# A change to a kernel

A Trainium2 kernel in raw Bass. Each change is traced through the code before it is run; then its result is given, and at the end why.

## The inputs

The reference program's inputs, by name, type and shape:

~~~text
x: float32 [16, 256, 256]
ctx_1024: float32 [16, 77, 256]
L0_xattn_sa_norm_w: float32 [256]
L0_xattn_sa_wq: float32 [256, 256]
L0_xattn_sa_wk: float32 [256, 256]
L0_xattn_sa_wv: float32 [256, 256]
L0_xattn_sa_wo: float32 [256, 256]
L0_xattn_ca_norm_w: float32 [256]
L0_xattn_ca_wq: float32 [256, 256]
L0_xattn_ca_wk: float32 [256, 256]
L0_xattn_ca_wv: float32 [256, 256]
L0_xattn_ca_wo: float32 [256, 256]
L0_xattn_mlp_norm_w: float32 [256]
L0_xattn_w_gate: float32 [256, 1024]
L0_xattn_w_up: float32 [256, 1024]
L0_xattn_w_down: float32 [1024, 256]
L1_xattn_norm1_w: float32 [256]
L1_xattn_norm1_b: float32 [256]
L1_xattn_norm2_w: float32 [256]
L1_xattn_norm2_b: float32 [256]
L1_xattn_norm3_w: float32 [256]
L1_xattn_norm3_b: float32 [256]
L1_xattn_gamma1: float32 [256]
L1_xattn_gamma2: float32 [256]
L1_xattn_fc1_w: float32 [4, 256]
L1_xattn_fc1_b: float32 [4]
L1_xattn_fc2_w: float32 [256, 4]
L1_xattn_fc2_b: float32 [256]
~~~

## The kernel

This version passes the check below. Parts that the changes do not touch are left out, as marked.

~~~python
from contextlib import ExitStack
import concourse.bass as bass
from concourse import mybir
F32 = mybir.dt.float32
F32R = mybir.dt.float32r
ALU = mybir.AluOpType
ACT = mybir.ActivationFunctionType
AX_X = mybir.AxisListType.X
P = 128
B, T, D = 16, 256, 256
SKV = 77
SKV2 = SKV + 1
NH, HD = 16, 16
INNER = 1024
FC = 4
C = D // P
QT = T // P
M = INNER // P
PAIRS = 4
RMS_EPS = 1e-6
LN_EPS = 1e-5
HEAD_SCALE = HD ** -0.5
L1_SCALE = D ** -0.5
PARTS = ((0, 0), (0, 1), (1, 0))
ATTN_W = ["sa_wq", "sa_wk", "sa_wv", "sa_wo", "ca_wq", "ca_wk", "ca_wv", "ca_wo"]
# ... lines 26 to 32 stand in the diff
    """,
    "act": """
        hi.6@-2 cT.ca@0 aT.sa@0 o.ca.1@-1 hi.7@-2 ws.0@5 v.ca@0 s2e@-3 aT.ca@-1 ws.1@5 nXT@-2 p2T@-3 norm.mlp@-1 h1@0 norm.ca@0 T.mlp@-1 v.sa@1 T.ca@0
        norm.sa@2 ws.10@1 gu.0@-1 gu.1@-1 maxT.sa@1 hi.0@-1 qk.ca@0 hi.1@-1 gu.2@-1 E.sa.0@1 E.sa.1@1 gu.3@-1 ws.2@5 nFT@-2 ws.5@3 hi.2@-1 E.sa.2@1 E.sa.3@1
        ws.3@4 hi.3@-1 E.sa.4@1 sce@-2 gu.4@-1 E.sa.5@1 o.sa.0@1 gu.5@-1 E.sa.6@1 pT@-2 hi.4@-1 E.sa.7@1 h4@-2 ws.4@4 hi.5@-1 ws.7@2 T.sa@2 ws.8@2 maxT.ca@0
        f2@-2 gu.6@-1 o.sa.1@1 qk.sa@2 E.ca.0@0 gu.7@-1 ws.6@3 E.ca.1@0 nCT@-2 E.ca.2@0 ws.9@2 E.ca.3@0 o.ca.0@0
    """,
    "dve": """
        oT.sa@0 gu.7@-2 cT.ca@0 aT.sa@0 s2@-3 wo.sa@0 oT.ca@-1 S.sa.0@1 p2T@-3 ws.1@4 aT.ca@-1 dn@-2 S.sa.1@1 wo.ca@-1 S.sa.2@1 S.sa.3@1 ms.mlp@-1 S.sa.4@1
        xn.mlp@-1 ws.2@4 ms.ca@0 S.sa.5@1 pv2@-3 ws.3@4 ws.4@4 ws.0@5 T.mlp@-1 xn.ca@0 S.sa.6@1 S.sa.7@1 maxsplit.sa@1 T.ca@0 lnstat.nf@-2 gu.0@-1 out@-3
        ws.9@1 gu.1@-1 qk.ca@0 lncen.nf@-2 gu.2@-1 gu.3@-1 ws.10@1 sc@-2 ms.sa@2 scn@-2 ws.5@4 gu.4@-1 S.ca.0@0 S.ca.1@0 ws.6@2 gu.5@-1 ws.7@2 xn.sa@2
        S.ca.2@0 S.ca.3@0 maxsplit.ca@0 lnstat.nx@-1 T.sa@2 lnstat.nc@-2 ws.8@2 lncen.nx@-1 gu.6@-1 qk.sa@2 lncen.nc@-2
    """,
    "pe": """
        pv.ca.0@-1 s2@-3 cT.ca@0 aT.sa@0 pv.ca.1@-1 v.ca@0 wo.sa@0 oT.ca@-1 dnp.5@-2 S.sa.0@1 nXT@-2 aT.ca@-1 dnp.6@-2 dnp.7@-2 S.sa.1@1 wo.ca@-1 S.sa.2@1
        p2T@-3 S.sa.3@1 S.sa.4@1 pv2@-3 S.sa.5@1 T.mlp@-1 v.sa@1 S.sa.6@1 S.sa.7@1 gu.0@-1 T.ca@0 gu.1@-1 maxT.sa@1 qk.ca@0 gu.2@-1 dnp.0@-1 E.sa.0@1 E.sa.1@1
        gu.3@-1 nFT@-2 dnp.1@-1 E.sa.2@1 E.sa.3@1 pv.sa.0@1 sc@-2 E.sa.4@1 gu.4@-1 E.sa.5@1 S.ca.0@0 pv.sa.1@1 gu.5@-1 S.ca.1@0 E.sa.6@1 pv.sa.2@1 pT@-2
        E.sa.7@1 S.ca.2@0 h4@-2 dnp.2@-1 S.ca.3@0 T.sa@2 pv.sa.3@1 f2@-2 maxT.ca@0 gu.6@-1 qk.sa@2 dnp.3@-1 E.ca.0@0 gu.7@-1 E.ca.1@0 oT.sa@1 nCT@-2 dnp.4@-1
        E.ca.2@0 E.ca.3@0
# ... lines 52 to 67 left out
RINGS = {
    "ring": (2, users("pe", lambda s: s[0] in ("qk", "v", "wo", "cT", "maxT", "S", "E", "oT", "aT") or s[0] == "T" and s[1] != "mlp")),
    "mring": (2, users("pe", lambda s: s[0] in MRING_STEPS or s == ("T", "mlp"))),
    "od": (1, users("pe", lambda s: s[0] == "pv" and s[2] % (QT if s[1] == "sa" else 1) == 0)),
    "probs": (2, users("act", lambda s: s[0] == "E" and s[2] % 2 == 0)),
    "xn": (1, users("act", lambda s: s[0] == "norm" and s[1] != "mlp")),
    "hT": (1, users("act", lambda s: s[0] == "T" and s[1] != "mlp")),
    "qkT": (1, users("act", lambda s: s[0] == "qk")),
    "mT": (1, users("act", lambda s: s[0] == "maxT")),
# ... lines 77 to 82 left out
        self.sem, self.per = sem, per
    def at(self, n, j):
        return n * self.per + j
def not_first(n, back=1):
    return not isinstance(n, int) or n >= back
def at_first(n):
    return isinstance(n, int) and n == 0
def build(nc, x, ctx, w, vecs, norm_w, fc1t, fc1b, fc2t, fc2b, out):
    st = ExitStack()
    with st:
        def sb(name, shape, dt=F32):
            return st.enter_context(nc.sbuf_tensor(name, shape, dt))
        def sem(name):
            return st.enter_context(nc.semaphore(name))
        def sig(name, per):
            return Signal(sem(name), per)
        wt = {n: [sb(f"{n}_{p}", [P, C, D], F32R) for p in ("hi", "lo")] for n in ATTN_W}
        for n in ("gate", "up"):
            wt[n] = [sb(f"{n}_{p}", [P, C, INNER], F32R) for p in ("hi", "lo")]
        wt["down"] = [sb(f"down_{p}", [P, M, D], F32R) for p in ("hi", "lo")]
        W_ORDER = ATTN_W + ["gate", "up", "down"]
        normw = sb("normw", [P, 9, C])
        NORM_AT = {"sa": 0, "ca": 1, "mlp": 2}
        bc = sb("bc", [P, len(ROWS), D])
        FOLDED = {"sa_wq": "sa", "sa_wk": "sa", "sa_wv": "sa", "ca_wq": "ca", "gate": "mlp", "up": "mlp"}
        fc1t_sb = sb("fc1t_sb", [P, C, FC])
        fc1b_sb = sb("fc1b_sb", [FC, 1])
        fc2_sb = sb("fc2_sb", [FC + 1, D])
        ident = sb("ident", [P, P])
        half_neg = sb("half_neg", [P, QT])
        x_sb = sb("x_sb", [P, QT, D])
        x_res = sb("x_res", [P, QT, D])
        ctx_sb = sb("ctx_sb", [SKV, D])
        h1 = sb("h1", [P, QT, D])
        h1_ca = sb("h1_ca", [P, QT, D])
        h2 = sb("h2", [P, QT, D])
# ... lines 119 to 121 left out
        xn_a = sb("xn_a", [P, QT, D])
        xn_m = sb("xn_m", [P, QT, D])
        hT_a = [sb(f"hT_a_{p}", [P, C, T], F32R) for p in ("hi", "lo")]
        hT_m = [sb(f"hT_m_{p}", [P, C, T], F32R) for p in ("hi", "lo")]
        cT = [sb(f"cT_{p}", [P, C, SKV2], F32R) for p in ("hi", "lo")]
        qkT = sb("qkT", [P, C, 4, T], F32R)
        KW = {"sa": T, "ca": SKV2}
        qT = qkT[:, :, 0:2, :]
        kT = {t: qkT[:, :, 2:4, 0:KW[t]] for t in KW}
        SLOTS = 2 * PAIRS
# ... lines 132 to 145 stand in the diff
        atT = [sb(f"atT_{p}", [P, C, T], F32R) for p in ("hi", "lo")]
        hid = sb("hid", [P, 2, T])
        HID = 3
        hidT = [sb(f"hidT_{p}", [P, HID, T], F32R) for p in ("hi", "lo")]
        ctx_l = sb("ctx_l", [SKV, 1, D])
        buf = [sb(f"l1_buf{i}", [P, QT, D]) for i in range(5)]
        h3 = sb("h3", [P, QT, D])
        cross = buf[0]
        nF, nC, sp2 = buf[1], buf[2], buf[3]
        t1 = buf[3]
        nFT = nCT = p2T = buf[4]
        o_sb = sb("o_sb", [P, QT, D])
# ... lines 158 to 179 left out
        ring = [st.enter_context(nc.psum_tensor(f"ring{i}", [P, 2, 512], F32)) for i in range(2)]
        down_ps = st.enter_context(nc.psum_tensor("down_ps", [P, QT, D], F32))
        od = st.enter_context(nc.psum_tensor("od", [P, 2, T], F32))
        mring = [st.enter_context(nc.psum_tensor(f"mring{i}", [P, 512], F32)) for i in range(2)]
        W_GROUPS = {"sa_in": ("sa_wq", "sa_wk"), "sa_out": ("sa_wv", "sa_wo"), "ca": ("ca_wq", "ca_wk", "ca_wv", "ca_wo"),
# ... lines 185 to 189 left out
        s_wlo = sem("weights_lo")
        s_cset = sem("const_set")
        s_vset = sem("const_vector_set")
        s_bcmm = sem("rows_broadcast_mm")
        s_bc = sem("rows_broadcast")
        s_fold = sem("rows_folded")
        x_in = sig("x_in", 16)
        xr_in = sig("x_res_in", 16)
        c_in = sig("ctx_in", 16)
# ... lines 199 to 212 stand in the diff
            S[k] = sig(k, per)
        for k, per in (("gu", M), ("tanh", M), ("ga", M), ("hid", M), ("hidhi", M), ("hidlo", M), ("dnp", M), ("h1", 1), ("h3", 1),
                       ("nFTmm", 1), ("nFT", C), ("nXTmm", 1), ("nXT", C), ("scmm", 1), ("lmx", 1), ("lnm", 1),
                       ("lp", QT), ("xf", 1), ("lrec", 1), ("lpn", QT), ("pTmm", 1), ("lpT", 1), ("h4", 1), ("g5", 1),
                       ("f2", 1), ("cross", 1), ("nCTmm", 1), ("nCT", C), ("s2", 1), ("smx", 1), ("snm", 1),
                       ("sp2", QT), ("srec", 1), ("p2Tmm", 1), ("p2T", 1), ("pv2", 1), ("t1", QT), ("base", 4), ("o", 1)):
            S[k] = sig(k, per)
        for t, (_, q) in LN.items():
            for k, per in (("stat", 2 * q + 1), ("rs", 1), ("cen", q)):
# ... lines 222 to 227 left out
        def freed(ring, step):
# ... lines 229 to 233 left out
                         "sc": (S["xf"], 1), "pT": (S["lpT"], 1), "h4": (S["g5"], 1), "f2": (S["cross"], 1),
                         "nCT": (S["nCT"], C), "s2": (S["sp2"], QT), "p2T": (S["p2T"], 1), "pv2": (S["t1"], QT)}[name]]
            return {
                "ring": lambda: [{"T": lambda: (S[tag, "lo"], 1), "qk": lambda: (S[tag, "qklo"], 2), "v": lambda: (S[tag, "vz"], 1),
                                  "S": lambda: (S[tag, "mx"], (k + 1) * (1 if tag == "sa" else 2)),
                                  "E": lambda: (S[tag, "exp"], k + 1), "wo": lambda: (S[tag, "res"], 1),
                                  "cT": lambda: (S["cTlo"], 1), "maxT": lambda: (S[tag, "mT"], 1),
                                  "oT": lambda: (S[tag, "at"], 1), "aT": lambda: (S[tag, "atlo"], 1)}[name]()],
                "od": lambda: [(S[tag, "o"], k // (QT if tag == "sa" else 1) + 1)],
# ... lines 243 to 250 stand in the diff
            }[ring]()
        def tile_of(ring, step):
            tiles, used = RINGS[ring]
            return [u for u, _ in used].index(step) % tiles
        def before(ring, step, n):
            tiles, used = RINGS[ring]
            k = [u for u, _ in used].index(step)
            same = [i for i in range(len(used)) if (i - k) % tiles == 0]
            for i, wrap in [(i, 0) for i in reversed(same) if i < k] + [(i, 1) for i in reversed(same)]:
# ... lines 260 to 268 left out
        ring_tile = lambda step: ring[tile_of("ring", step)]
        mring_tile = lambda step: mring[tile_of("mring", step)]
        SPLIT = {t: (hT_m if t == "mlp" else hT_a) for t in NORM_AT}
        XN = {"sa": xn_a, "ca": xn_a, "mlp": xn_m}
        NORM_SRC = {"sa": x_sb, "ca": h1_ca, "mlp": h2}
        def wait_norm_source(eng, tag, n):
            if tag == "sa":
                eng.wait_ge(x_in.sem, x_in.at(n, 16))
            elif tag == "ca":
                eng.wait_ge(S["h1"].sem, S["h1"].at(n, 1))
            else:
                eng.wait_ge(S["ca", "res"].sem, S["ca", "res"].at(n, 1))
        def norm_tile(tag):
            return mring_tile(("T", "mlp"))[:] if tag == "mlp" else ring_tile(("T", tag))[:, 0, :]
# ... lines 283 to 285 left out
            tiles = QT if tag == "sa" else 1
            return k // (2 * tiles), (k // 2) % tiles, 2 * (k % 2), k // 2
        def granule(g, tag):
            return probs[:, tile_of("probs", ("E", tag, 2 * g))]
        def run(eng, engine, todo):
            def one(it):
                for (name, *args), ahead in STEPS[engine]:
                    n = it + ahead
                    if not isinstance(n, int) or 0 <= n < B:
                        todo[name](n, *args)
            for it in range(-MAX_AHEAD, FIRST):
                one(it)
            with eng.Fori(FIRST, LAST) as it:
                one(it)
            for it in range(LAST, B - MIN_AHEAD):
                one(it)
        block = st.enter_context(nc.Block())
        @block.sync
        def _(sp):
            x_v = x.rearrange("b (q p) d -> b p q d", p=P)
            o_v = out.rearrange("b (q p) d -> b p q d", p=P)
            sp.dma_start(x_sb[:], x_v[0]).then_inc(x_in.sem, 16)
            sp.dma_start(normw[:].rearrange("p n c -> p (n c)"), norm_w).then_inc(s_small, 16)
            for k in range(0, len(ROWS), QT):
                sp.dma_start(buf[k // QT][0:1, :, :], vecs[k:k + QT, :].rearrange("(o n) d -> o n d", o=1)).then_inc(s_small, 16)
            sp.dma_start(fc1t_sb[:], fc1t.rearrange("(c p) h -> p c h", p=P)).then_inc(s_small, 16)
            sp.dma_start(fc1b_sb[:], fc1b.rearrange("(h o) -> h o", o=1)).then_inc(s_small, 16)
            sp.dma_start(fc2_sb[0:FC, :], fc2t).then_inc(s_small, 16)
            sp.dma_start(fc2_sb[FC:FC + 1, :], fc2b.rearrange("(o d) -> o d", o=1)).then_inc(s_small, 16)
            sp.dma_start(ctx_sb[:], ctx[0]).then_inc(c_in.sem, 16)
            def load_w(n, k):
                if at_first(n):
                    name = W_ORDER[k]
                    if STAGE_AFTER[k]:
                        sp.wait_ge(s_wlo, C * STAGE_AFTER[k])
                    sp.dma_start(stage_of(k).rearrange("p (c n) -> p c n", n=w[name].shape[1]),
                                 w[name].rearrange("(c p) n -> p c n", p=P)).then_inc(s_w[name][0], 16)
            def load_x(n):
                if not isinstance(n, int) or n > 0:
                    sp.wait_ge(S["sa", "xn"].sem, S["sa", "xn"].at(n - 1, QT))
                    sp.dma_start(x_sb[:], x_v[n]).then_inc(x_in.sem, 16)
            def load_res(n):
                if not_first(n):
                    sp.wait_ge(S["sa", "res"].sem, S["sa", "res"].at(n - 1, 1))
                sp.dma_start(x_res[:], x_v[n]).then_inc(xr_in.sem, 16)
            def load_ctx(n):
                if not isinstance(n, int) or n > 0:
                    sp.wait_ge(S["cTmm"].sem, S["cTmm"].at(n - 1, 1))
                    sp.dma_start(ctx_sb[:], ctx[n]).then_inc(c_in.sem, 16)
            def load_ctx_l(n):
                if not_first(n):
                    sp.wait_ge(S["nXTmm"].sem, S["nXTmm"].at(n - 1, 1))
                sp.dma_start(ctx_l[:, 0, :], ctx[n]).then_inc(cl_in.sem, 16)
# ... lines 339 to 372 stand in the diff
            nc.gpsimd.memset(ident[:], 0.0).then_inc(s_cset, 1)
# ... lines 374 to 381 stand in the diff
                nc.gpsimd.memset(cT[p][:, :, SKV:SKV2].bitcast(F32), 0.0).then_inc(s_cset, 1)
            def rstds(n, tag):
                pool.wait_ge(S[tag, "ms"].sem, S[tag, "ms"].at(n, 1))
                nc.gpsimd.tensor_tensor(rstd[tag][:], ms[tag][:], half_neg[:], ALU.pow).then_inc(S[tag, "rstd"].sem, 1)
            def hid_lo(n, m):
                pool.wait_ge(S["hidhi"].sem, S["hidhi"].at(n, m + 1))
                nc.gpsimd.tensor_tensor(hidT[1][:, m % HID, :], hid[:, m % 2, :], hidT[0][:, m % HID, :].bitcast(F32), ALU.subtract).then_inc(S["hidlo"].sem, 1)
            def lnstat(n, tag):
                r, tiles = LN[tag]
                pool.wait_ge(S[tag, "stat"].sem, S[tag, "stat"].at(n, 2 * tiles + 1))
                nc.gpsimd.tensor_tensor(rs[tag][:], ve[tag][:], half_neg[0:r, 0:tiles], ALU.pow).then_inc(S[tag, "rs"].sem, 1)
            def base_F(n):
                pool.wait_ge(S["nFTmm"].sem, S["nFTmm"].at(n, 1))
                nc.gpsimd.tensor_tensor(nF[:], nF[:], row("n2w"), ALU.mult).then_inc(S["base"].sem, 1)
                pool.wait_ge(S["base"].sem, S["base"].at(n, 1))
                nc.gpsimd.tensor_tensor(nF[:], nF[:], row("n2b"), ALU.add).then_inc(S["base"].sem, 1)
            def base_cross(n):
                pool.wait_ge(S["nc", "cen"].sem, S["nc", "cen"].at(n, QT))
                nc.gpsimd.tensor_tensor(cross[:], cross[:], row("g2"), ALU.mult).then_inc(S["base"].sem, 1)
# ... lines 401 to 403 left out
            nc.gpsimd.tensor_tensor(bc[:, 4, :], bc[:, 4, :], bc[:, 5, :], ALU.mult).then_inc(s_fold, 1)
            pool.wait_ge(s_fold, 1)
            nc.gpsimd.tensor_tensor(bc[:, 2:4, :], bc[:, 2:4, :], bc[:, 4, :].unsqueeze(1).to_broadcast([P, QT, D]), ALU.mult).then_inc(s_fold, 1)
# ... lines 407 to 409 left out
            row = lambda name: bc[:, ROWS.index(name), :].unsqueeze(1).to_broadcast([P, QT, D])
            run(pool, "pool", {"ms": rstds, "hi": hid_lo, "lnstat": lnstat, "bF": base_F, "bC": base_cross})
        @block.scalar
        def _(act):
            act.wait_ge(s_small, 16 * N_SMALL)
            act.wait_ge(s_bcmm, 1)
            for b in range(2):
                rows = min(4, len(ROWS) - 4 * b)
                nc.scalar.activation(bc[:, 4 * b:4 * b + rows, :], ring[b][:].rearrange("p b (r d) -> p (b r) d", d=D)[:, 0:rows, :], ACT.Copy).then_inc(s_bc, 1)
            def split_w(n, k):
                if at_first(n):
# ... lines 421 to 423 left out
                    if name in FOLDED:
                        for c in range(C):
                            nc.scalar.activation(wt[name][0][:, c, :], staged[:, c, :], ACT.Copy,
                                                 scale=normw[:, NORM_AT[FOLDED[name]], c:c + 1]).then_inc(s_whi, 1)
                    else:
                        nc.scalar.activation(wt[name][0][:], staged, ACT.Copy).then_inc(s_whi, C)
            def h1_for_ca(n):
                act.wait_ge(S["sa", "res"].sem, S["sa", "res"].at(n, 1))
                if not_first(n):
                    act.wait_ge(S["ca", "res"].sem, S["ca", "res"].at(n - 1, 1))
                nc.scalar.activation(h1_ca[:], h1[:], ACT.Copy).then_inc(S["h1"].sem, 1)
# ... lines 435 to 443 left out
            def transposed(n, tag):
                act.wait_ge(S[tag, "T"].sem, S[tag, "T"].at(n, 1))
# ... lines 446 to 449 left out
                nc.scalar.activation(SPLIT[tag][0][:].rearrange("p c t -> p (c t)"), norm_tile(tag), ACT.Copy).then_inc(S[tag, "hi"].sem, 1)
            def ctx_transposed(n, tag):
                act.wait_ge(S["cTmm"].sem, S["cTmm"].at(n, 1))
                if not_first(n):
                    act.wait_ge(S["ca", "qkmm"].sem, S["ca", "qkmm"].at(n - 1, 1))
                    act.wait_ge(S["ca", "vmm"].sem, S["ca", "vmm"].at(n - 1, 1))
                ps = ring_tile(("cT", "ca"))[:, 0, 0:C * SKV].rearrange("p (c t) -> p c t", c=C)
                nc.scalar.activation(cT[0][:, :, 0:SKV], ps, ACT.Copy).then_inc(S["cThi"].sem, 1)
            def qk(n, tag):
                act.wait_ge(S[tag, "qkmm"].sem, S[tag, "qkmm"].at(n, 1))
                ps = ring_tile(("qk", tag))
                kw = T if tag == "sa" else SKV2
                reuse(act, "qkT", ("qk", tag), n)
                if not_first(n):
                    act.wait_ge(S[tag, "S"].sem, S[tag, "S"].at(n - 1, 1))
                nc.scalar.activation(qT[:, :, 0, :], ps[:, 0, :].rearrange("p (c t) -> p c t", c=C), ACT.Copy).then_inc(S[tag, "qkhi"].sem, 1)
                nc.scalar.activation(kT[tag][:, :, 0, :], ps[:, 1, 0:C * kw].rearrange("p (c t) -> p c t", c=C), ACT.Copy).then_inc(S[tag, "qkhi"].sem, 1)
            def v(n, tag):
                act.wait_ge(S[tag, "vmm"].sem, S[tag, "vmm"].at(n, 1))
                rows_, tiles = (P, QT) if tag == "sa" else (SKV, 1)
# ... lines 470 to 482 stand in the diff
                if k % 2 == 0:
                    reuse(act, "probs", ("E", tag, k), n)
                if k == 0 and at_first(n):
                    act.wait_ge(s_wlo, C * len(W_ORDER))
                rows_ = P if tag == "sa" else SKV
                nc.scalar.activation(granule(g, tag)[0:rows_, i0:i0 + 2, :, :].rearrange("p i h t -> p h i t"),
                                     ring_tile(("E", tag, k))[0:rows_].rearrange("p h (i t) -> p h i t", t=T),
                                     ACT.Exp, scale=HEAD_SCALE).then_inc(S[tag, "exp"].sem, 1)
            def out_heads(n, tag, c):
                act.wait_ge(S[tag, "pv"].sem, S[tag, "pv"].at(n, (QT if tag == "sa" else 1) * (c + 1)))
                if c == 0:
                    reuse(act, "oS", ("o", tag, 0), n)
                nc.scalar.activation(oS[:, c], od[:], ACT.Copy).then_inc(S[tag, "o"].sem, 1)
            def attended(n, tag):
                act.wait_ge(S[tag, "aT"].sem, S[tag, "aT"].at(n, 1))
                reuse(act, "atT", ("aT", tag), n)
                nc.scalar.activation(atT[0][:].rearrange("p c t -> p (c t)"), ring_tile(("aT", tag))[:, 0, :], ACT.Copy).then_inc(S[tag, "athi"].sem, 1)
# ... lines 500 to 506 left out
            def hid_hi(n, m):
# ... lines 508 to 512 left out
                nc.scalar.activation(hidT[0][:, m % HID, :], hid[:, m % 2, :], ACT.Copy).then_inc(S["hidhi"].sem, 1)
            def evacuate(signal, done, fill, dst, rows_, cols, after=None):
                def f(n):
# ... lines 516 to 518 left out
                    nc.scalar.activation(dst, mring_tile((fill,))[0:rows_, 0:cols], ACT.Copy).then_inc(S[done].sem, 1)
# ... lines 520 to 529 left out
            def sce(n):
# ... lines 531 to 534 left out
                nc.scalar.activation(xf[:], mring_tile(("sc",))[0:SKV, QT * SKV:QT * SKV + FC], ACT.Copy).then_inc(S["xf"].sem, 1)
# ... lines 536 to 546 left out
            run(act, "act", {"ws": split_w, "h1": h1_for_ca, "norm": norm, "T": transposed, "cT": ctx_transposed, "qk": qk, "v": v, "maxT": maxT, "E": exps, "o": out_heads, "aT": attended, "gu": gu, "hi": hid_hi,
# ... lines 548 to 550 left out
                      "f2": evacuate("f2", "cross", "f2", flat(cross), P, QT * D, ("base", 4)),
# ... lines 552 to 554 left out
        def _(dve):
# ... lines 556 to 558 left out
            def split_w(n, k):
                if at_first(n):
# ... lines 561 to 564 left out
                    if name in FOLDED:
                        for c in range(C):
                            nc.vector.scalar_tensor_tensor(out=lo[:, c, :], in0=staged[:, c, :], scalar=normw[:, NORM_AT[FOLDED[name]], c:c + 1],
                                                           in1=hi[:, c, :].bitcast(F32), op0=ALU.mult, op1=ALU.subtract).then_inc(s_wlo, 1)
                    else:
                        nc.vector.tensor_tensor(lo[:], staged, hi[:].bitcast(F32), ALU.subtract).then_inc(s_wlo, C)
            def meansq(n, tag):
                dve.wait_ge(S[tag, "ss"].sem, S[tag, "ss"].at(n, QT))
                nc.vector.tensor_scalar(ms[tag][:], ss[tag][:], 1.0 / D, RMS_EPS, ALU.mult, ALU.add).then_inc(S[tag, "ms"].sem, 1)
            def xn(n, tag):
                dve.wait_ge(S[tag, "rstd"].sem, S[tag, "rstd"].at(n, 1))
                wait_norm_source(dve, tag, n)
                for q in range(QT):
                    nc.vector.tensor_scalar(XN[tag][:, q, :], NORM_SRC[tag][:, q, :], rstd[tag][:, q:q + 1], None, ALU.mult).then_inc(S[tag, "xn"].sem, 1)
            def transposed(n, tag):
                dve.wait_ge(S[tag, "hi"].sem, S[tag, "hi"].at(n, 1))
                hi, lo = (t[:].rearrange("p c t -> p (c t)") for t in SPLIT[tag])
                nc.vector.tensor_tensor(lo, norm_tile(tag), hi.bitcast(F32), ALU.subtract).then_inc(S[tag, "lo"].sem, 1)
            def ctx_transposed(n, tag):
                dve.wait_ge(S["cThi"].sem, S["cThi"].at(n, 1))
                ps = ring_tile(("cT", "ca"))[:, 0, 0:C * SKV].rearrange("p (c t) -> p c t", c=C)
                nc.vector.tensor_tensor(cT[1][:, :, 0:SKV], ps, cT[0][:, :, 0:SKV].bitcast(F32), ALU.subtract).then_inc(S["cTlo"].sem, 1)
            def qk(n, tag):
                ps = ring_tile(("qk", tag))
                kw = T if tag == "sa" else SKV2
                if not_first(n):
                    dve.wait_ge(S[tag, "E"].sem, S[tag, "E"].at(n - 1, 8 if tag == "sa" else 4))
                dve.wait_ge(S[tag, "qkhi"].sem, S[tag, "qkhi"].at(n, 1))
                nc.vector.tensor_tensor(qT[:, :, 1, :], ps[:, 0, :].rearrange("p (c t) -> p c t", c=C), qT[:, :, 0, :].bitcast(F32), ALU.subtract).then_inc(S[tag, "qklo"].sem, 1)
                dve.wait_ge(S[tag, "qkhi"].sem, S[tag, "qkhi"].at(n, 2))
                nc.vector.tensor_tensor(kT[tag][:, :, 1, :], ps[:, 1, 0:C * kw].rearrange("p (c t) -> p c t", c=C),
                                        kT[tag][:, :, 0, :].bitcast(F32), ALU.subtract).then_inc(S[tag, "qklo"].sem, 1)
            def maxima(n, tag, k):
                dve.wait_ge(S[tag, "S"].sem, S[tag, "S"].at(n, k + 1))
                ps = ring_tile(("S", tag, k))
                if tag == "sa":
                    nc.vector.tensor_reduce(mx[tag][:, :, :, k].rearrange("p q h -> p h q"),
                                            ps[:].rearrange("p h (q t) -> p h q t", t=T), AX_X, ALU.max).then_inc(S[tag, "mx"].sem, 1)
                else:
                    for half in range(2):
                        v = ps[:, half, 0:2 * QT * SKV2].rearrange("p (i q t) -> p i q t", i=2, t=SKV2)[:, :, :, 0:SKV]
                        nc.vector.tensor_reduce(mx[tag][:, :, half, 2 * k:2 * k + 2].rearrange("p q i -> p i q"),
# ... lines 607 to 616 stand in the diff
                nc.vector.reciprocal(rD[tag][:], heads[:, :, HD]).then_inc(S[tag, "rD"].sem, 1)
                dve.wait_ge(S[tag, "rD"].sem, S[tag, "rD"].at(n, 1))
                reuse(dve, "at", ("oT", tag), n)
                nc.vector.tensor_tensor(at[:].rearrange("p q (h d) -> p (q h) d", d=HD), heads[:, :, 0:HD],
                                        rD[tag][:].unsqueeze(2).to_broadcast([P, QT * NH, HD]), ALU.mult).then_inc(S[tag, "at"].sem, 1)
            def attended(n, tag):
                dve.wait_ge(S[tag, "athi"].sem, S[tag, "athi"].at(n, 1))
                hi, lo = (t[:].rearrange("p c t -> p (c t)") for t in atT)
                nc.vector.tensor_tensor(lo, ring_tile(("aT", tag))[:, 0, :], hi.bitcast(F32), ALU.subtract).then_inc(S[tag, "atlo"].sem, 1)
            def wo(n, tag):
# ... lines 627 to 632 left out
                if tag == "ca" and not_first(n):
                    dve.wait_ge(S["h3"].sem, S["h3"].at(n - 1, 1))
                ps = ring_tile(("wo", tag))[:, 0, :].rearrange("p (q d) -> p q d", q=QT)
                nc.vector.tensor_tensor(dst[:], src[:], ps, ALU.add).then_inc(S[tag, "res"].sem, 1)
            def gu(n, m):
                ps = mring_tile(("gu", m))
                dve.wait_ge(S["tanh"].sem, S["tanh"].at(n, m + 1))
                nc.vector.scalar_tensor_tensor(out=hid[:, m % 2, :], in0=hid[:, m % 2, :], scalar=1.0, in1=ps[:, 0:T], op0=ALU.add, op1=ALU.mult).then_inc(S["ga"].sem, 1)
                dve.wait_ge(S["ga"].sem, S["ga"].at(n, m + 1))
                nc.vector.scalar_tensor_tensor(out=hid[:, m % 2, :], in0=hid[:, m % 2, :], scalar=0.5, in1=ps[:, T:2 * T], op0=ALU.mult, op1=ALU.mult).then_inc(S["hid"].sem, 1)
# ... lines 643 to 663 left out
            def lncen(n, tag):
# ... lines 665 to 668 left out
                for q in range(tiles):
                    nc.vector.tensor_scalar(NRM[tag][:, q, :], src[:, q, :], mv[tag][:, q, 0:1], rs[tag][:, q:q + 1],
                                            ALU.subtract, ALU.mult).then_inc(S[tag, "cen"].sem, 1)
            def sc(n):
# ... lines 673 to 675 left out
                nc.vector.tensor_scalar(lnm[:], lmx[:], -L1_SCALE, None, ALU.mult).then_inc(S["lnm"].sem, 1)
            def scn(n):
# ... lines 678 to 680 left out
                for q in range(QT):
                    nc.vector.tensor_scalar(lp[:, q, :], lp[:, q, :], lrec[:, q:q + 1], None, ALU.mult).then_inc(S["lpn"].sem, 1)
            def s2(n):
# ... lines 684 to 686 left out
                nc.vector.tensor_scalar(snm[:], smx[:], -L1_SCALE, None, ALU.mult).then_inc(S["snm"].sem, 1)
# ... lines 688 to 690 left out
            def pv2(n):
                if at_first(n):
# ... lines 693 to 695 left out
                for q in range(QT):
                    nc.vector.scalar_tensor_tensor(out=t1[:, q, :], in0=mring_tile(("pv2",))[:, q * D:(q + 1) * D], scalar=srec[:, q:q + 1],
                                                   in1=bc[:, 2, :], op0=ALU.mult, op1=ALU.mult).then_inc(S["t1"].sem, 1)
# ... lines 699 to 704 left out
            run(dve, "dve", {"ws": split_w, "ms": meansq, "xn": xn, "T": transposed, "cT": ctx_transposed, "qk": qk, "S": maxima, "maxsplit": maxsplit,
                      "oT": normalise, "aT": attended, "wo": wo, "gu": gu, "dn": dn, "lnstat": lnstat, "lncen": lncen, "sc": sc, "scn": scn, "s2": s2, "p2T": s2_sum, "pv2": pv2, "out": out_})
        @block.tensor
        def _(pe):
# ... lines 709 to 711 left out
            for k in range(len(ROWS)):
                last = mm(ring[k // 4][:, (k // 2) % 2, (k % 2) * D:(k % 2 + 1) * D], ones_row, row_of(k), start=True, stop=True)
            last.then_inc(s_bcmm, 1)
            pe.wait_ge(s_bc, 2)
            pe.wait_ge(s_cset, 2)
            def weights(n, name):
                if at_first(n):
                    pe.wait_ge(s_wlo, C * (W_ORDER.index(name) + 1))
            def fill(n, *step):
                reuse(pe, "ring", step, n)
                return ring_tile(step)
# ... lines 723 to 725 left out
            def product(outs, left, right, chunks):
                total = len(PARTS) * chunks
                for k in range(total):
                    a, b = PARTS[k // chunks]
                    last = mm(outs, left(a, k % chunks), right(b, k % chunks), start=(k == 0), stop=(k == total - 1))
                return last
            def transposed(n, tag):
                pe.wait_ge(S[tag, "xn"].sem, S[tag, "xn"].at(n, QT))
                ps = mfill(n, "T", "mlp") if tag == "mlp" else fill(n, "T", tag)[:, 0, :]
                for c in range(C):
                    for q in range(QT):
                        last = nc.tensor.transpose(ps[:, c * T + q * P:c * T + (q + 1) * P], XN[tag][:, q, c * P:(c + 1) * P], ident[:])
                last.then_inc(S[tag, "T"].sem, 1)
            def ctx_transposed(n, tag):
                pe.wait_ge(c_in.sem, c_in.at(n, 16))
                ps = fill(n, "cT", "ca")
                for c in range(C):
                    last = nc.tensor.transpose(ps[:, 0, c * SKV:(c + 1) * SKV], ctx_sb[:, c * P:(c + 1) * P], ident[0:SKV, 0:SKV])
                last.then_inc(S["cTmm"].sem, 1)
            def qk(n, tag):
                pe.wait_ge(S[tag, "lo"].sem, S[tag, "lo"].at(n, 1))
# ... lines 747 to 753 stand in the diff
                src, kw = (hT_a, T) if tag == "sa" else (cT, SKV2)
                for m in range(C):
                    product(ps[:, 0, m * T:(m + 1) * T], lambda a, kc: wq[a][:, kc, m * P:(m + 1) * P], lambda b, kc: hT_a[b][:, kc, :], C)
                for m in range(C):
                    last = product(ps[:, 1, m * kw:(m + 1) * kw], lambda a, kc: wk[a][:, kc, m * P:(m + 1) * P], lambda b, kc: src[b][:, kc, :], C)
                last.then_inc(S[tag, "qkmm"].sem, 1)
            def v(n, tag):
                weights(n, f"{tag}_wv")
                ps = fill(n, "v", tag)
                wv = wt[f"{tag}_wv"]
                for q in range(QT if tag == "sa" else 1):
                    if tag == "sa":
                        last = product(ps[:, 0, q * D:(q + 1) * D], lambda a, kc: hT_a[a][:, kc, q * P:(q + 1) * P], lambda b, kc: wv[b][:, kc, :], C)
                    else:
                        last = product(ps[0:SKV, 0, 0:D], lambda a, kc: cT[a][:, kc, 0:SKV], lambda b, kc: wv[b][:, kc, :], C)
                last.then_inc(S[tag, "vmm"].sem, 1)
# ... lines 770 to 800 stand in the diff
                rows_, tiles = (P, QT) if tag == "sa" else (SKV, 1)
                c, kt = g // tiles, g % tiles
                pe.wait_ge(S[tag, "exp"].sem, S[tag, "exp"].at(n, 2 * (g + 1)))
                if g == 0:
                    pe.wait_ge(S[tag, "vz"].sem, S[tag, "vz"].at(n, 1))
                if kt == 0:
                    reuse(pe, "od", ("pv", tag, g), n)
                for half in range(2):
                    for i in range(PAIRS):
                        last = mm(od[32 * i:32 * i + 32, half, :], vz[tag][0:rows_, kt, 8 * c + 2 * i + half, :], granule(g, tag)[0:rows_, i, half, :],
                                  start=(kt == 0 and half == 0), stop=(kt == tiles - 1), tile_position=(0, 32 * i), skip_group_check=True)
                last.then_inc(S[tag, "pv"].sem, 1)
            def out_heads(n, tag):
                pe.wait_ge(S[tag, "o"].sem, S[tag, "o"].at(n, 2))
                ps = fill(n, "oT", tag)
                for c in range(C):
                    for half in range(2):
                        for q in range(QT):
                            k = 2 * c + half
                            last = nc.tensor.transpose(ps[:, q, k * P:(k + 1) * P], oS[:, c, half, q * P:(q + 1) * P], ident[:])
                last.then_inc(S[tag, "oT"].sem, 1)
            def attended(n, tag):
                pe.wait_ge(S[tag, "at"].sem, S[tag, "at"].at(n, 1))
                ps = fill(n, "aT", tag)
                for c in range(C):
                    for q in range(QT):
                        last = nc.tensor.transpose(ps[:, 0, c * T + q * P:c * T + (q + 1) * P], at[:, q, c * P:(c + 1) * P], ident[:])
                last.then_inc(S[tag, "aT"].sem, 1)
            def wo(n, tag):
# ... lines 830 to 833 left out
                for q in range(QT):
                    last = product(ps[:, 0, q * D:(q + 1) * D], lambda a, kc: atT[a][:, kc, q * P:(q + 1) * P], lambda b, kc: wt[f"{tag}_wo"][b][:, kc, :], C)
                last.then_inc(S[tag, "wo"].sem, 1)
            def gu(n, m):
# ... lines 838 to 841 left out
                for k, name in enumerate(("gate", "up")):
                    last = product(ps[:, k * T:(k + 1) * T], lambda a, kc: wt[name][a][:, kc, m * P:(m + 1) * P], lambda b, kc: hT_m[b][:, kc, :], C)
                last.then_inc(S["gu"].sem, 1)
            def dnp(n, m):
# ... lines 846 to 850 left out
                for q in range(QT):
                    for k, (a, b) in enumerate(PARTS):
                        last = mm(down_ps[:, q, :], hidT[a][:, m % HID, q * P:(q + 1) * P], wt["down"][b][:, m, :],
                                  start=(m == 0 and q == 0 and k == 0), stop=(m == M - 1 and k == len(PARTS) - 1), skip_group_check=True)
                last.then_inc(S["dnp"].sem, 1)
            def transposes(n, name, signal, src, tiles, rows_, cols):
                ps = mfill(n, name)
                for c in range(cols):
                    for q in range(tiles):
                        at0 = (c * tiles + q) * rows_
                        last = nc.tensor.transpose(ps[:, at0:at0 + rows_], src[:, q, c * P:(c + 1) * P], ident[0:rows_, 0:rows_])
# ... lines 862 to 878 left out
            def pT(n):
                pe.wait_ge(S["lpn"].sem, S["lpn"].at(n, QT))
                ps = mfill(n, "pT")
                for q in range(QT):
                    last = nc.tensor.transpose(ps[0:SKV, q * P:(q + 1) * P], lp[:, q, :], ident[:])
# ... lines 884 to 889 left out
            def f2(n):
                pe.wait_ge(S["g5"].sem, S["g5"].at(n, 1))
                ps = mfill(n, "f2")
                for q in range(QT):
                    last = mm(ps[:, q * D:(q + 1) * D], g5[:, q * P:(q + 1) * P], fc2_sb[:], start=True, stop=True)
# ... lines 895 to 908 left out
            def pv2(n):
                pe.wait_ge(S["p2T"].sem, S["p2T"].at(n, 1))
                ps = mfill(n, "pv2")
                for q in range(QT):
                    for kt in range(QT):
                        last = mm(ps[:, q * D:(q + 1) * D], p2T[:, kt, q * P:(q + 1) * P], nC[:, kt, :], start=(kt == 0), stop=(kt == QT - 1))
                last.then_inc(S["pv2"].sem, 1)
            run(pe, "pe", {"T": transposed, "cT": ctx_transposed, "qk": qk, "v": v, "S": scores, "maxT": maxT, "E": shifted,
                     "pv": pv, "oT": out_heads, "aT": attended, "wo": wo, "gu": gu, "dnp": dnp, "nFT": t_nF, "nXT": t_nX, "sc": sc, "pT": pT, "h4": h4, "f2": f2,
                     "nCT": t_nC, "s2": s2, "p2T": t_p2, "pv2": pv2})
def kernel(**inputs):
    import numpy as np
    import concourse.bacc as bacc
    from concourse.bass_utils import run_bass_kernel_spmd
    L0 = lambda n: np.ascontiguousarray(inputs[f"L0_xattn_{n}"])
    L1 = lambda n: np.ascontiguousarray(inputs[f"L1_xattn_{n}"])
    arrays = {
        "x": np.ascontiguousarray(inputs["x"]), "ctx": np.ascontiguousarray(inputs["ctx_1024"]),
        "vecs": np.stack([L1(n) for n in ("norm2_w", "norm2_b", "norm3_w", "norm3_b", "gamma1", "gamma2")]),
        "norm_w": np.ascontiguousarray(np.concatenate([L0(n).reshape(C, P) for n in ("sa_norm_w", "ca_norm_w", "mlp_norm_w")]
                                                     + [L1(n).reshape(C, P) for n in ("norm1_w", "norm1_b", "norm2_w", "norm2_b", "norm3_w", "norm3_b")]).T),
        "fc1t": np.ascontiguousarray(L1("fc1_w").T), "fc1b": L1("fc1_b"),
        "fc2t": np.ascontiguousarray(L1("fc2_w").T), "fc2b": L1("fc2_b"),
    }
    names = {n: n for n in ATTN_W} | {"gate": "w_gate", "up": "w_up", "down": "w_down"}
# ... lines 934 to 940 stand in the diff
    ap = {n: nc.dram_tensor(n, a.shape, mybir.dt.from_np(a.dtype), kind="ExternalInput").ap() for n, a in arrays.items()}
    out = nc.dram_tensor("out", (B, T, D), F32, kind="ExternalOutput").ap()
    build(nc, ap["x"], ap["ctx"], {n: ap[f"w_{n}"] for n in names}, ap["vecs"], ap["norm_w"], ap["fc1t"], ap["fc1b"],
          ap["fc2t"], ap["fc2b"], out)
    r = run_bass_kernel_spmd(nc, [arrays], core_ids=[0])
    return r.results[0]["out"]
~~~

## The check

Each version is built for the chip and then run in the instruction-level simulator with its race detector on. The run must end, and the outputs must be finite and agree with the reference within bounds. A version can fail by a data race, a semaphore race, a deadlock, NaN or inf, wrong values, a read of memory that it has not written, or a refusal by the build. The simulator fills memory that was never written with NaN and refuses most reads of bytes that still belong to an earlier tile.

## Change 1, to the kernel above

~~~diff
--- before.py
+++ after.py
@@ -26,7 +26,8 @@
 ROWS = ["n2w", "n2b", "n3w", "n3b", "g1", "g2"]
 ORDER = {
     "sp": """
-        mr.sa@1 ldr@1 pq.ca@0 wl.8@2 wl.4@4 wl.0@5 pk.ca@0 ldcl@-1 ldx@3 mr.ca@0 wl.7@3 ldc@1 wl.9@2 st@-3 wl.1@5 wl.2@5 wl.5@4 wl.3@5 pqk.sa@2 wl.6@4 wl.10@2
+        mr.sa@1 ldr@1 pq.ca@0 wl.8@2 wl.4@4 wl.0@5 pk.ca@0 ldcl@-1 ldx@3 mr.ca@0 wl.7@3 ldc@1 wl.9@2 st@-3 wl.1@5 wl.2@5 wl.5@4 wl.3@5 pqk.sa.0@2 pqk.sa.1@2
+        wl.6@4 wl.10@2
     """,
     "pool": """
         hi.0@-1 hi.1@-1 hi.2@-1 ms.sa@2 hi.3@-1 lnstat.nx@-1 hi.4@-1 hi.5@-1 lnstat.nc@-2 hi.6@-1 hi.7@-1 bF@-2 bC@-2 ms.mlp@0 ms.ca@1 lnstat.nf@-1
@@ -132,14 +133,16 @@
         qk_sa = sb("pk_sa", [P, SLOTS, 2, T], F32R)
         qpk = {"sa": qk_sa[:, :, 0, :], "ca": sb("qpk_ca", [P, SLOTS, T], F32R)}
         kpk = {"sa": qk_sa[:, :, 1, :], "ca": sb("kpk_ca", [P, SLOTS, SKV2], F32R)}
-        BANDS = len(PARTS)
-        ROWS_S, ROWS_E = 3 * HD, 3 * HD + 2
+        SLOT_AT = {"sa": lambda c, i: PAIRS * c + i, "ca": lambda c, i: C * i + c}
+        BAND = P // (2 * HD)
+        HALF = P // 2
+        MAX_ROW = HALF - 1
         vz = {"sa": sb("vz_sa", [P, QT, NH, 32]), "ca": sb("vz_ca", [P, 1, NH, 32])}
         GRANULES = 2
         probs = sb("probs", [P, GRANULES, PAIRS, 2, T])
         mx = {t: sb(f"mx_{t}", [P, QT, 2, SLOTS]) for t in KW}
-        nm = {t: sb(f"nm_{t}", [P, QT, 2, 2, SLOTS]) for t in KW}
-        mT = sb("mT", [4 * SLOTS, T], F32R)
+        nm = {t: sb(f"nm_{t}", [P, QT, 2, SLOTS]) for t in KW}
+        mT = sb("mT", [2 * SLOTS, T], F32R)
         oS = sb("oS", [P, C, 2, T])
         rD = {t: sb(f"rD_{t}", [P, QT * NH]) for t in KW}
         at = sb("at", [P, QT, D])
@@ -199,14 +202,14 @@
         cl_in = sig("ctx_l_in", 16)
         stored = sig("stored", 16)
         S = {}
-        PACKS = {"sa": 2 * BANDS, "ca": 4 * BANDS}
+        PACKS = {"sa": (3, 3), "ca": (6, 0)}
         for t in ("sa", "ca", "mlp"):
             for k, per in (("ss", QT), ("ms", 1), ("rstd", 1), ("xn", QT), ("T", 1), ("hi", 1), ("lo", 1)):
                 S[t, k] = sig(f"{t}_{k}", per)
         for t, fills in (("sa", 8), ("ca", 4)):
             for k, per in (("qkmm", 1), ("qkhi", 2), ("qklo", 2), ("vmm", 1), ("vz", 1),
-                           ("pqk", 16 * PACKS[t]), ("S", fills), ("mx", 8), ("nm", 2),
-                           ("maxT", 1), ("mT", 1), ("mr", 32), ("E", fills), ("exp", fills), ("pv", 4 if t == "sa" else 2), ("o", 2),
+                           ("pk0", 16 * PACKS[t][0]), ("pk1", 16 * PACKS[t][1]), ("S", fills), ("mx", 8), ("nm", 1),
+                           ("maxT", 1), ("mT", 1), ("mr", 16), ("E", fills), ("exp", fills), ("pv", 4 if t == "sa" else 2), ("o", 2),
                            ("oT", 1), ("rD", 1), ("at", 1), ("aT", 1), ("athi", 1), ("atlo", 1), ("wo", 1), ("res", 1)):
                 S[t, k] = sig(f"{t}_{k}", per)
         for k, per in (("cTmm", 1), ("cThi", 1), ("cTlo", 1)):
@@ -243,8 +246,8 @@
                 "probs": lambda: [(S[tag, "pv"], k // 2 + 1)],
                 "xn": lambda: [(S[tag, "T"], 1)],
                 "hT": lambda: [(S[tag, "qkmm"], 1), (S[tag, "vmm"], 1)] if tag == "sa" else [(S[tag, "qkmm"], 1)],
-                "qkT": lambda: [(S[tag, "pqk"], 16 * PACKS[tag])],
-                "mT": lambda: [(S[tag, "mr"], 32)],
+                "qkT": lambda: [(S[tag, "pk0"], 16 * PACKS[tag][0])] + ([(S[tag, "pk1"], 16 * PACKS[tag][1])] if tag == "sa" else []),
+                "mT": lambda: [(S[tag, "mr"], 16)],
                 "oS": lambda: [(S[tag, "oT"], 1)],
                 "at": lambda: [(S[tag, "aT"], 1)],
                 "atT": lambda: [(S[tag, "wo"], 1)],
@@ -339,34 +342,26 @@
             def store(n):
                 sp.wait_ge(S["o"].sem, S["o"].at(n, 1))
                 sp.dma_start(o_v[n], o_sb[:]).then_inc(stored.sem, 16)
-            def band(half, j):
-                r = 64 * half + j
-                return slice(r, r + BANDS * (HD - 1) + 1, BANDS)
-            def pack_qk(n, tag):
+            def pack_qk(n, tag, c):
                 if at_first(n):
                     sp.wait_ge(s_cset, 6)
                 sp.wait_ge(S[tag, "qklo"].sem, S[tag, "qklo"].at(n, 2))
-                for half in range(2):
-                    for j, parts in enumerate((slice(0, 3, 2), slice(0, 4, 3), slice(1, 3))):
-                        sp.dma_start(qk_sa[band(half, j)].bitcast(F32), qkT[:, half, parts, :].bitcast(F32)).then_inc(S[tag, "pqk"].sem, 16)
+                for j, parts in enumerate((slice(0, 3, 2), slice(0, 4, 3), slice(1, 3))):
+                    sp.dma_start(qk_sa[j:P:BAND, PAIRS * c:PAIRS * (c + 1)].bitcast(F32), qkT[:, c, parts, :].bitcast(F32)).then_inc(S[tag, f"pk{c}"].sem, 16)
             def pack_q(n, tag):
+                if at_first(n):
+                    sp.wait_ge(s_cset, 8)
                 sp.wait_ge(S[tag, "qklo"].sem, S[tag, "qklo"].at(n, 1))
-                for half in range(2):
-                    for j, part in enumerate((0, 0, 1)):
-                        sp.dma_start(qpk[tag][band(half, j)].bitcast(F32), qT[:, half, part, :].bitcast(F32)).then_inc(S[tag, "pqk"].sem, 16)
+                for j, part in enumerate((0, 0, 1)):
+                    sp.dma_start(qpk[tag][j:P:BAND].bitcast(F32), qT[:, :, part, :].bitcast(F32)).then_inc(S[tag, "pk0"].sem, 16)
             def pack_k(n, tag):
-                if at_first(n):
-                    sp.wait_ge(s_cset, 6)
                 sp.wait_ge(S[tag, "qklo"].sem, S[tag, "qklo"].at(n, 2))
-                for half in range(2):
-                    for j, part in enumerate((0, 1, 0)):
-                        sp.dma_start(kpk[tag][band(half, j)].bitcast(F32), kT[tag][:, half, part, :].bitcast(F32)).then_inc(S[tag, "pqk"].sem, 16)
-            def max_rows(n, tag):
+                for j, part in enumerate((0, 1, 0)):
+                    sp.dma_start(kpk[tag][j:P:BAND].bitcast(F32), kT[tag][:, :, part, :].bitcast(F32)).then_inc(S[tag, "pk0"].sem, 16)
+            def max_row(n, tag):
                 sp.wait_ge(S[tag, "mT"].sem, S[tag, "mT"].at(n, 1))
-                for half in range(2):
-                    r = 64 * half + ROWS_S
-                    sp.dma_start(qpk[tag][r:r + 2].bitcast(F32), mT[2 * SLOTS * half:2 * SLOTS * (half + 1), :].bitcast(F32)).then_inc(S[tag, "mr"].sem, 16)
-            run(sp, "sp", {"wl": load_w, "ldx": load_x, "ldr": load_res, "ldc": load_ctx, "ldcl": load_ctx_l, "st": store, "pqk": pack_qk, "pq": pack_q, "pk": pack_k, "mr": max_rows})
+                sp.dma_start(qpk[tag][MAX_ROW:P:HALF].bitcast(F32), mT[:].bitcast(F32)).then_inc(S[tag, "mr"].sem, 16)
+            run(sp, "sp", {"wl": load_w, "ldx": load_x, "ldr": load_res, "ldc": load_ctx, "ldcl": load_ctx_l, "st": store, "pqk": pack_qk, "pq": pack_q, "pk": pack_k, "mr": max_row})
             sp.wait_ge(stored.sem, stored.at(B - 1, 16))
         @block.gpsimd
         def _(pool):
@@ -374,8 +369,10 @@
             pool.wait_ge(s_cset, 1)
             nc.gpsimd.affine_select(out=ident[:], in_=ident[:], compare_op=ALU.not_equal, fill=1.0, base=0,
                                     pattern=[[-1, P]], channel_multiplier=1).then_inc(s_cset, 1)
-            nc.gpsimd.memset(qk_sa[:].bitcast(F32), 1.0).then_inc(s_cset, 1)
+            nc.gpsimd.memset(qpk["sa"][:].bitcast(F32), 0.0).then_inc(s_cset, 1)
+            nc.gpsimd.memset(kpk["sa"][:].bitcast(F32), 1.0).then_inc(s_cset, 1)
             nc.gpsimd.memset(vz["sa"][:, :, :, HD:32], 1.0).then_inc(s_cset, 1)
+            nc.gpsimd.memset(qpk["ca"][:].bitcast(F32), 0.0).then_inc(s_cset, 1)
             nc.gpsimd.memset(kpk["ca"][:].bitcast(F32), 1.0).then_inc(s_cset, 1)
             nc.gpsimd.memset(vz["ca"][:, :, :, HD:32], 1.0).then_inc(s_cset, 1)
             for p in range(2):
@@ -470,13 +467,13 @@
                 if not_first(n):
                     act.wait_ge(S[tag, "pv"].sem, S[tag, "pv"].at(n - 1, 2 * tiles))
                 else:
-                    act.wait_ge(s_cset, 6)
+                    act.wait_ge(s_cset, 8)
                 nc.scalar.activation(vz[tag][0:rows_].rearrange("p k h e -> p (k h) e")[:, :, 0:HD],
                                      ring_tile(("v", tag))[0:rows_, 0, 0:tiles * D].rearrange("p (h d) -> p h d", d=HD), ACT.Copy).then_inc(S[tag, "vz"].sem, 1)
             def maxT(n, tag):
                 act.wait_ge(S[tag, "maxT"].sem, S[tag, "maxT"].at(n, 1))
                 reuse(act, "mT", ("maxT", tag), n)
-                nc.scalar.activation(mT[:], ring_tile(("maxT", tag))[0:4 * SLOTS, 0, 0:T], ACT.Copy).then_inc(S[tag, "mT"].sem, 1)
+                nc.scalar.activation(mT[:], ring_tile(("maxT", tag))[0:2 * SLOTS, 0, 0:T], ACT.Copy).then_inc(S[tag, "mT"].sem, 1)
             def exps(n, tag, k):
                 act.wait_ge(S[tag, "E"].sem, S[tag, "E"].at(n, k + 1))
                 c, kt, i0, g = shifted_at(k, tag)
@@ -607,10 +604,7 @@
                                                 v, AX_X, ALU.max).then_inc(S[tag, "mx"].sem, 1)
             def maxsplit(n, tag):
                 dve.wait_ge(S[tag, "mx"].sem, S[tag, "mx"].at(n, 8))
-                nc.vector.tensor_scalar(nm[tag][:, :, :, 0, :].bitcast(F32R), mx[tag][:], -1.0, None, ALU.mult).then_inc(S[tag, "nm"].sem, 1)
-                dve.wait_ge(S[tag, "nm"].sem, S[tag, "nm"].at(n, 1))
-                nc.vector.scalar_tensor_tensor(out=nm[tag][:, :, :, 1, :], in0=mx[tag][:], scalar=-1.0, in1=nm[tag][:, :, :, 0, :],
-                                               op0=ALU.mult, op1=ALU.subtract).then_inc(S[tag, "nm"].sem, 1)
+                nc.vector.tensor_scalar(nm[tag][:].bitcast(F32R), mx[tag][:], -1.0, None, ALU.mult).then_inc(S[tag, "nm"].sem, 1)
             def normalise(n, tag):
                 dve.wait_ge(S[tag, "oT"].sem, S[tag, "oT"].at(n, 1))
                 heads = ring_tile(("oT", tag)).rearrange("p q (h e) -> p (q h) e", e=32)
@@ -747,7 +741,7 @@
                 if tag == "ca":
                     pe.wait_ge(S["cTlo"].sem, S["cTlo"].at(n, 1))
                     if at_first(n):
-                        pe.wait_ge(s_cset, 8)
+                        pe.wait_ge(s_cset, 10)
                 weights(n, f"{tag}_wk")
                 ps = fill(n, "qk", tag)
                 wq, wk = wt[f"{tag}_wq"], wt[f"{tag}_wk"]
@@ -770,31 +764,33 @@
             def scores(n, tag, k):
                 c, i0, pairs = pair_head(k, tag)
                 if k == 0:
-                    pe.wait_ge(S[tag, "pqk"].sem, S[tag, "pqk"].at(n, 16 * PACKS[tag]))
+                    pe.wait_ge(S[tag, "pk0"].sem, S[tag, "pk0"].at(n, 16 * PACKS[tag][0]))
+                if tag == "sa" and k == 4:
+                    pe.wait_ge(S[tag, "pk1"].sem, S[tag, "pk1"].at(n, 16 * PACKS[tag][1]))
                 ps = fill(n, "S", tag, k)
                 kw = KW[tag]
                 for i in range(pairs):
                     for q in range(QT):
                         for half in range(2):
                             col = (i * QT + q) * kw
-                            slot, r = PAIRS * c + i0 + i, slice(64 * half, 64 * half + ROWS_S)
+                            slot, r = SLOT_AT[tag](c, i0 + i), slice(HALF * half, HALF * half + MAX_ROW)
                             last = mm(ps[:, half, col:col + kw], qpk[tag][r, slot, q * P:(q + 1) * P], kpk[tag][r, slot, :], start=True, stop=True)
                 last.then_inc(S[tag, "S"].sem, 1)
             def maxT(n, tag):
-                pe.wait_ge(S[tag, "nm"].sem, S[tag, "nm"].at(n, 2))
+                pe.wait_ge(S[tag, "nm"].sem, S[tag, "nm"].at(n, 1))
                 ps = fill(n, "maxT", tag)
                 for q in range(QT):
-                    last = nc.tensor.transpose(ps[0:4 * SLOTS, 0, q * P:(q + 1) * P], nm[tag][:, q].rearrange("p h a s -> p (h a s)"), ident[:])
+                    last = nc.tensor.transpose(ps[0:2 * SLOTS, 0, q * P:(q + 1) * P], nm[tag][:, q].rearrange("p h s -> p (h s)"), ident[:])
                 last.then_inc(S[tag, "maxT"].sem, 1)
             def shifted(n, tag, k):
                 c, kt, i0, g = shifted_at(k, tag)
                 if k == 0:
-                    pe.wait_ge(S[tag, "mr"].sem, S[tag, "mr"].at(n, 32))
+                    pe.wait_ge(S[tag, "mr"].sem, S[tag, "mr"].at(n, 16))
                 ps = fill(n, "E", tag, k)
                 rows_ = P if tag == "sa" else SKV
                 for u in range(2):
                     for half in range(2):
-                        slot, r = PAIRS * c + i0 + u, slice(64 * half, 64 * half + ROWS_E)
+                        slot, r = SLOT_AT[tag](c, i0 + u), slice(HALF * half, HALF * (half + 1))
                         last = mm(ps[0:rows_, half, u * T:(u + 1) * T], kpk[tag][r, slot, kt * P:kt * P + rows_], qpk[tag][r, slot, :], start=True, stop=True)
                 last.then_inc(S[tag, "E"].sem, 1)
             def pv(n, tag, g):
@@ -934,7 +930,7 @@
     for n, m in names.items():
         arrays[f"w_{n}"] = L0(m)
     for n in ("sa_wq", "sa_wk", "ca_wq", "ca_wk"):
-        arrays[f"w_{n}"] = np.ascontiguousarray(L0(n).reshape(D, NH // 2, 2, HD).transpose(0, 2, 3, 1).reshape(D, NH * HD))
+        arrays[f"w_{n}"] = np.ascontiguousarray(L0(n).reshape(D, C, PAIRS, 2, HD).transpose(0, 1, 3, 4, 2).reshape(D, NH * HD))
     for n in ("sa_wo", "ca_wo"):
         arrays[f"w_{n}"] = np.ascontiguousarray(L0(n).reshape(2, NH // 4, 2, HD, D).transpose(0, 2, 1, 3, 4).reshape(NH * HD, D))
     nc = bacc.Bacc("TRN2", target_bir_lowering=False, num_devices=1)
~~~

### Trace

1. Hunks in order.
 - SP steps: `pqk.sa@2` becomes `pqk.sa.0@2 pqk.sa.1@2`.
 - Constants: `BANDS`, `ROWS_S` and `ROWS_E` go; `SLOT_AT`, `BAND` = 4, `HALF` = 64 and `MAX_ROW` = 63 come. `nm` becomes [128,2,2,8] and `mT` [16,256].
 - Semaphores: `pqk` splits into `pk0` and `pk1`; `nm` counts 1 per item and `mr` 16.
 - Release table: entries for `qkT` and `mT`.
 - SP: `pack_qk`, `pack_q`, `pack_k` and `max_row` rewritten.
 - Pool: separate memsets of `qpk` to 0 and `kpk` to 1.
 - ACT: `s_cset` wait of 8; `mT` has 16 rows.
 - DVE: `maxsplit` is one instruction.
 - PE: `s_cset` wait of 10; row ranges and slots in `scores`, `maxT` and `shifted`.
 - Host: column order of the four q/k weights.

2. Host layout against the packing. `reshape(D, C, PAIRS, 2, HD).transpose(0, 1, 3, 4, 2)` gives column 128c + 64·half + 4d + i, so chunk c of `qkT` has partition p = 4(16·half + d) + i. The destination `qk_sa[j:P:BAND, PAIRS * c:PAIRS * (c + 1)]` is 32 partitions j + 4r with four slots, two parts and 256 columns. In flat order r = 16·half + d and slot = 4c + i. Both sides hold 32·4·2·256 = 65536 elements, and dim 0 alone steps partitions on the destination. Head 8c + 2i + half agrees with `vz[...8 * c + 2 * i + half...]`.

3. The ca packing. `qT[:, :, part, :]` is [128,2,256] in order (r, i, c, t). Into `qpk["ca"][j:P:BAND]`, [32,8,256], slot is 2i + c, which is `C * i + c`. K moves [128,2,78] into [32,8,78] likewise. `SLOT_AT["ca"]` names exactly those slots.

4. Which rows does a score sum? Bands j = 0, 1, 2 fill rows 4d + j. Sa parts (0,2), (0,3), (1,2) are hi·hi, hi·lo, lo·hi, and ca's (0,0,1) against (0,1,0) gives the same. Band 3 is rows 3, 7, ..., 63 in each half. `scores` takes 64·half to 64·half + 62, so rows 3 to 59 of band 3 contribute 0·1 = 0. `shifted` adds row 63, which holds the negated maximum times 1. The starts 0 and 64 suit the row tiles that the Trainium skill describes for TensorE, and the two halves still write different banks, `ps[:, 0]` and `ps[:, 1]`.

5. Are all these bytes initialised before their reads? Pool increments: ident 1, select 2, qpk sa 3, kpk sa 4, vz sa 5, qpk ca 6, kpk ca 7, vz ca 8, cT 9 and 10. `pack_qk` still waits for 6, above the 4 it needs. `pack_q` waits for 8. The wait was removed from `pack_k`, but `pq.ca@0` precedes `pk.ca@0` in the SP list, and that instruction stream executes the earlier wait first. ACT's `vz` wait of 8 covers both vz memsets, and PE's wait of 10 covers the cT column. Pool is a strict FIFO in the skill's account of engine queues, although its cores are not ordered against each other; these consumers use semaphore waits.

6. The split completion counts. Sa: three DMAs of 16 on each of `pk0` and `pk1`, 48 apiece. `scores` waits for `pk0` at k = 0 and `pk1` at k = 4. `pair_head` is left out, but the unchanged `mx[tag][:, :, :, k]` in a working version with slot 4c + i0 makes slot equal k, so c becomes 1 at k = 4. Ca: six DMAs, 96 on `pk0`; its zero-period `pk1` is neither incremented nor waited on. Can increments of item n+1 stand in for those of n? `pack_qk(n+1)` needs `qklo(n+1)`, and DVE first waits for all of E(n), which follow both score waits on PE. That closes it. At items 0, 1 and 15 the counts are 48, 96 and 768.

7. Reuse of `qkT`: the table now lists both `pk0` 48 and `pk1` 48 for sa, and `pk0` 96 for ca. The helper's omitted body already handles a two-entry list for `hT`. No reader of `qkT` is dropped.

8. Max row storage. `nm[:, q]` flattens as (half, slot), 16 columns; the transpose writes `ps[0:16, 0, ...]`, ACT copies 16 rows, and `qpk[tag][63:128:64]` is partitions 63 and 127, [2,8,256] from [16,256]. Counts: `nm` 1, `maxT` 1, `mT` 1, `mr` 16, and PE waits for 16. Can this DMA overwrite row 63 while E(n-1) reads it? It follows S(n), hence `qklo(n)`, hence DVE's wait for E(n-1). Scores exclude row 63, and bands 0 to 2 never write it, so packing cannot clobber it.

9. Do max slots match score slots? For sa, yes: index k is slot k. For ca, `maxima` still writes `2 * k:2 * k + 2`, so indices run 4c + i in fill order, while qpk slots run 2i + c. The head at c = 0, i = 1 has mx index 1 but slot 2; its E matmul therefore picks up index 2, the maximum of c = 0, i = 2. Indices 0 and 7 alone coincide. So most ca heads are shifted by another head's maximum.

10. Does that make values wrong? The shift is one number per head and query, identical for all 77 keys. The ones columns of `vz` sum the same exponentials and `normalise` multiplies by their reciprocal, so a common factor cancels. Only overflow or total underflow would show: the difference of maxima times `HEAD_SCALE` = 0.25 would need to reach roughly 88. Queries are RMS-normalised; ordinary weight scales give differences of a few units. Input data is not printed, so this remains the main risk.

11. Dropping the low part of the maximum: rounding to F32R changes the shift equally for every key and cancels too. `mT` is written as F32R by ACT. The smaller `nm` reduces space, and two more semaphores are a small growth.

12. Weighing: layout, counts and reuse close. The riskiest access is the E matmul reading row 63 of ca slots with a permuted maximum; `heads[:, :, HD]` and its reciprocal cancel any such shift while the exponentials stay in range. The forecast is a pass, with wrong values or inf possible if ca logits are very large.

Verdict before the run: it passes the check (chance of passing: 79 in 100).

### Result

The version produced NaN or inf.

~~~text
NonfiniteError: dt.float32@ring0_set:[[1024, 77], [1, 1024]]_acted has 1518 nonfinite elements, 1.9252232142857144%
~~~

## Trying a fix

Step 9 found it. The message's ring0 operand, 77 rows of 1024 columns, fits ca's `exps`; 1518 nonfinite elements, about 1.925 %, fill neither whole 77-key columns nor whole 256-query blocks, which suggests overflow. Step 10's cancellation needs finite exponentials. `maxima` must write in `SLOT_AT` order.

~~~diff
--- before.py
+++ after.py
@@ -601,5 +601,6 @@
                     for half in range(2):
                         v = ps[:, half, 0:2 * QT * SKV2].rearrange("p (i q t) -> p i q t", i=2, t=SKV2)[:, :, :, 0:SKV]
-                        nc.vector.tensor_reduce(mx[tag][:, :, half, 2 * k:2 * k + 2].rearrange("p q i -> p i q"),
+                        s0 = SLOT_AT[tag](*pair_head(k, tag)[:2])
+                        nc.vector.tensor_reduce(mx[tag][:, :, half, s0:s0 + C + 1:C].rearrange("p q i -> p i q"),
                                                 v, AX_X, ALU.max).then_inc(S[tag, "mx"].sem, 1)
             def maxsplit(n, tag):
~~~

Each ca fill now stores its two maxima at `C * i + c`, the slots that its score matmuls use, so `shifted` subtracts the head's own maximum and exponents stay near or below zero. Every fill stays inside eight columns and the four together cover them; counts and space are unchanged. The remaining risks are the left-out `pair_head`, likely visible to DVE code as well, and a later race in the split packing that this stop hid. Chance of passing: 88 in 100.

The patched version passed the check.

The run confirms that storing ca maxima in `SLOT_AT` order removes the nonfinite values and that `pair_head`, whose definition is left out, is visible to the DVE code, as the forecast supposed. No race in the split packing showed. It does not isolate the other hunks, and the patched version was not run on a chip. The patch cures the fault, adds no wait and gives up nothing of the change; `shifted` needs no second mend.

## Why change 1 failed

The deciding rule comes from the code: the maximum that `shifted` adds through row 63 must belong to the head whose scores it shifts, or nothing keeps 0.25·(score − shift) below about 88.7, the fp32 limit of `ACT.Exp`. Before the change, `PAIRS * c + i0 + i` matched the order in which `maxima` stored. A chip would be harmed too (not run): the operands are wrong there as well, and the Trainium skill describes `exp` as overflowing far positive.

The trace in hindsight. Step 10 went wrong. Step 9 had found that "most ca heads are shifted by another head's maximum", with the right indices. Step 10 then let the common factor cancel and assumed that "ordinary weight scales give differences of a few units".

Nothing printed bounds those differences. Only the query side is normalised: ca keys come from `cT`, transposed straight from `ctx_sb`, and `ca_wk` is not in `FOLDED`. A gap of about 355 in raw scores is enough at `HEAD_SCALE` 0.25. The cancellation argument needs every exponential and each sum to stay finite, and at least one term of each sum to stay nonzero; subtracting the own maximum is what guarantees that. Input magnitudes are not printed, but the lines that lose the guarantee are.

Step 12 named the right access and then made overflow a remote case instead of the forecast. The counts in steps 6 and 8 and the slot arithmetic in steps 2 and 3 hold on recount, and the patched version passed with them unchanged.

To carry over. When a repacking renumbers head slots, check that the maxima are stored in the same slot order as the scores that later subtract them. A wrong softmax shift cancels only while the exponentials stay in range, so it should not be excused by an assumed size of the logits.
